# Bidirectional selective-scan (Mamba) block with conditioned normalisation and gated MLP

A Trainium2 kernel in raw Bass, and a series of changes to it. Each change is traced through the code, then its result is given.

`main_phase` runs 16 passes (two directions, eight batch pairs) of 128 scan steps: PE forms decay exponents and inputs in PSUM, ACT exponentiates and carries state, DVE scans, Pool forms products, and SP moves scratch data. Beside each pass but the last, generators named `unit` prepare the next pass as numbered jobs, where PE fills a PSUM bank and adds one to `full`, and ACT drains it and adds one to `freed`. `unit(0)` runs whole before the passes on `first_banks[n % 4]`; later units take banks that `job_slots` books by step. `add_up` accumulates scan outputs into `y` in two halves per chunk, `read_y` copies them to `ysb`, and SP stores them. `output_phase` then applies the output projection, the second normalisation and the MLP, with semaphores ordering all engines.

## The inputs

The reference program's inputs, by name, type and shape:

~~~text
x: float32 [16, 256, 256]
cond_1024: float32 [16, 256]
L0_cond_adaln_mamba_w: float32 [256, 768]
L0_cond_adaln_mamba_b: float32 [768]
L0_cond_adaln_mlp_w: float32 [256, 768]
L0_cond_adaln_mlp_b: float32 [768]
L0_cond_mlp_w1: float32 [256, 512]
L0_cond_mlp_w2: float32 [256, 512]
L0_cond_mlp_w3: float32 [512, 256]
L0_cond_fwd_in_w: float32 [256, 1024]
L0_cond_fwd_xproj_w: float32 [512, 640]
L0_cond_fwd_dt_bias: float32 [512]
L0_cond_fwd_A_log: float32 [512, 64]
L0_cond_fwd_D: float32 [512]
L0_cond_fwd_out_w: float32 [512, 256]
L0_cond_bwd_in_w: float32 [256, 1024]
L0_cond_bwd_xproj_w: float32 [512, 640]
L0_cond_bwd_dt_bias: float32 [512]
L0_cond_bwd_A_log: float32 [512, 64]
L0_cond_bwd_D: float32 [512]
L0_cond_bwd_out_w: float32 [512, 256]
~~~

## The kernel

This version passes the check below. Parts that the changes do not touch are left out, as marked.

~~~python
import concourse.bass as bass
from concourse import mybir
from contextlib import ExitStack
fp32 = mybir.dt.float32
bf16 = mybir.dt.bfloat16
ALU = mybir.AluOpType
ACT = mybir.ActivationFunctionType
BATCH, SEQ, DM = 16, 256, 256
COND = 256
DI, DS = 512, 64
MLP = 512
EPS = 1e-5
P = 128
CB = 2
CH = BATCH // CB
T = CB * SEQ
TB = T // P
MB = DM // P
CK = COND // P
JB = DI // P
DIRS = 2
PASSES = DIRS * CH
TC = 32
NCH = SEQ // TC
TT = 16
NTB = TC // TT
RT = 4
SPN = P // TT
STEPS = RT // 2 * SPN
SD = 2 * TT
QT = 4
QG = TC // QT
JP = NCH * STEPS
PAIRS = JP // 2
PW = DI + 2 * DS
SHIFT1, SCALE1, GATE1, SHIFT2, SCALE2, GATE2 = (MB * k for k in range(6))
NMOD = 6 * MB
def hold(sp, count, sem, value):
    sp.wait_ge(sem, value)
    sp.sem_inc(count, 1)
def identity_matrix(pool, tile, made, n):
    pool.memset(tile, 1.0).then_inc(made, 1)
    pool.wait_ge(made, n + 1)
    pool.affine_select(out=tile, in_=tile, compare_op=ALU.is_equal, fill=0.0, base=0,
                       pattern=[[-1, P]], channel_multiplier=1).then_inc(made, 1)
def main_phase(nc, x, cond, w_mod, b_mod, w_in, w_xp, dt_bias, a_log, mod, scr):
    ctx = ExitStack()
    with ctx:
        def sb(name, shape, dt=fp32):
            return ctx.enter_context(nc.sbuf_tensor(name, shape, dt))
        def pb(name, shape):
            return ctx.enter_context(nc.psum_tensor(name, shape, fp32))
        def sem(name):
            return ctx.enter_context(nc.semaphore(name))
        NDA, NPR, NDD, NM, NDT = 4, 4, 5, 4, 3
        QR = P // RT
        COLS = SD * TC
        H = COLS // 2
        HALF = STEPS // 2
        HALVES = PASSES * NCH * 2
# ... lines 61 to 133 left out
        summed = sem("b_summed")
        y_read = sem("b_y_read")
        y_stored = [sem(f"b_y_stored{n}") for n in range(2)]
        mod_loaded = sem("b_mod_loaded")
# ... lines 138 to 153 left out
        bent = sem("b_bent")
        logged = sem("b_logged")
        nd_made = sem("b_nd_made")
        dt_made = sem("b_dt_made")
        u_made = sem("b_u_made")
        xs_stored = [sem(f"b_xs_stored{n}") for n in range(JB)]
        sz_stored = [sem(f"b_sz_stored{n}") for n in range(JB)]
        dt_stored = [sem(f"b_dt_stored{n}") for n in range(JB)]
        ut_stored = [sem(f"b_ut_stored{n}") for n in range(2)]
        c_stored = sem("b_c_stored")
        b_stored = sem("b_b_stored")
        SCAN0, EXP0, DIAG0, CW0, Y0, CARRY0 = 32, 4, 16, 4, 1, 4
        U_DMAS, B_DMAS, D_DMAS, C_DMAS, F_DMAS = RT * NTB, RT * NTB, RT * CB, CB, 2 * CB
        CSTEPS = JP - STEPS
        SILUS = 2 * JB
        XZ_JOB = (0, 2, 4, 6, 8, 24, 27, 29)
        DT_JOB = (10, 13, 16, 20)
        BC_JOB = (12, 15)
        UT_JOB = (18, 22, 23, 26)
        BT_JOB, UNIT_JOBS = 19, 31
        XZ_SLOT = ((0, 2), (4, 6), (8, 10), (12, 14), (16, 18), (86, 88), (98, 100), (104, 106))
        DT_SLOT, DT_SPAN = (22, 38, 54, 70), 3
        BC_SLOT, BC_SPAN = (32, 48), 3
        UT_SLOT, UT_SPAN = (64, 80, 82, 96), (2, 2, 1, 1)
        BT_SLOT = 66
        TURN_SLOT = (112, 116)
        STAT_AT = {32: 0, 34: 1, 36: 2, 38: 3}
        AGGR_AT = {40: 0, 42: 1, 44: 2, 46: 3}
        def first_job(q):
            return MB + q * UNIT_JOBS + q // DIRS * MB
        def turn_job(c):
            return first_job(c * DIRS) - MB
        def job_slots(q):
            base, at = first_job(q), {}
            for i in range(SILUS):
                for b in range(CB):
                    at[XZ_SLOT[i][b]] = (base + XZ_JOB[i] + b, 1)
            for j in range(JB):
                for b in range(CB):
                    at[DT_SLOT[j] + 4 * b] = (base + DT_JOB[j] + b, DT_SPAN)
                at[UT_SLOT[j]] = (base + UT_JOB[j], UT_SPAN[j])
            for b in range(CB):
                at[BC_SLOT[b]] = (base + BC_JOB[b], BC_SPAN)
# ... lines 197 to 204 left out
            def give(what, until):
                n = min(range(NDT), key=lambda b: free_at[b])
                bank[what], before[what] = n, held_by[n]
                free_at[n], held_by[n] = until, what
# ... lines 209 to 219 left out
        def job_bank(n):
            return first_banks[n % 4] if n < first_job(1) else e[bank_of["job", n]]
        def scanned_to(p, j):
            return p * JP + (j + 1 + SCAN0)
        def exped_to(p, unit):
            return p * (2 * JP) + (unit + 1 + EXP0)
        def carried_to(p, j):
            return p * CSTEPS + (j - STEPS + 1 + CARRY0)
        def hin_to(p, j):
            return p * CSTEPS + (j - STEPS + 1 + CARRY0)
        def loaded_to(p, c, dmas):
            return p * (NCH // 2 * dmas * 16) + (c // 2 + 1) * dmas * 16
        def place(j):
            c, k = divmod(j, STEPS)
            return c, k, k % 2, k // 2
        def wait_steps(n):
            for _ in range(n):
                yield
        with nc.Block() as block:
            @block.sync
            def _(sp):
                def load_x(c):
                    sp.dma_start(xn[:, :, :], x[c * CB:(c + 1) * CB, :, :].rearrange("b (h p) m -> p (b h) m", p=P)
                                 ).then_inc(x_loaded, 16)
                def load_win(q):
                    sp.dma_start(win[:, :, :], w_in[q % DIRS].rearrange("(k p) n -> p k n", p=P)).then_inc(win_loaded, 16)
                def load_wxp(q):
                    sp.dma_start(wxp[:, :, :], w_xp[q % DIRS].rearrange("(k p) n -> p k n", p=P)).then_inc(wxp_loaded, 16)
                def unit(q):
                    base = first_job(q)
                    def channels(what, j):
                        return scr[what][q, j * P:(j + 1) * P, :]
                    def put_xs(j):
                        hold(sp, sp_passed, silu_made, q * SILUS + j + 1)
                        sp.dma_start(channels("xs", j), xs[:, j, :]).then_inc(xs_stored[j], 16)
                    def put_sz(j):
                        hold(sp, sp_passed, silu_made, q * SILUS + JB + j + 1)
                        sp.dma_start(channels("sz", j), sd[:, j, :]).then_inc(sz_stored[j], 16)
                    def put_dt(j):
                        hold(sp, sp_passed, dt_made, q * JB + j + 1)
                        sp.dma_start(channels("dt", j), sd[:, j, :]).then_inc(dt_stored[j], 16)
                    def put_ut(j):
                        hold(sp, sp_passed, freed, base + UT_JOB[j] + 1)
                        rows = scr["ut"][q].rearrange("(k p) n -> p k n", p=P)
                        sp.dma_start(rows[:, :, j * P:(j + 1) * P], uT[:, j % 2, :, :]).then_inc(ut_stored[j % 2], 16)
                    if q % DIRS == 0 and q // DIRS + 1 < CH:
                        hold(sp, sp_passed, full, turn_job(q // DIRS) + MB)
                        load_x(q // DIRS + 1)
                    put_xs(0)
                    yield
                    for j in range(1, JB):
                        put_xs(j)
                    yield
                    put_sz(0)
                    put_dt(0)
                    yield
                    hold(sp, sp_passed, freed, base + BC_JOB[CB - 1] + 1)
                    sp.dma_start(scr["c"][q], bc[DS:2 * DS, :]).then_inc(c_stored, 16)
                    put_dt(1)
                    yield
                    put_ut(0)
                    hold(sp, sp_passed, freed, base + BT_JOB + 1)
                    sp.dma_start(scr["b"][q].rearrange("(k p) n -> p k n", p=P),
                                 bt[:, :, :, :, :].rearrange("p b h e s -> p (b h) (e s)")).then_inc(b_stored, 16)
                    put_dt(2)
                    yield
                    put_ut(1)
                    if q + 1 < PASSES:
                        hold(sp, sp_passed, full, base + DT_JOB[JB - 1] + CB)
                        load_wxp(q + 1)
                    put_ut(2)
                    put_dt(3)
                    yield
                    put_ut(3)
                    put_sz(1)
                    put_sz(2)
                    if q + 1 < PASSES:
                        hold(sp, sp_passed, full, base + UNIT_JOBS)
                        load_win(q + 1)
                    put_sz(3)
                    yield
                def load(p, c):
# ... lines 302 to 306 left out
                    for r in range(RT):
                        for v in range(NTB):
                            sp.dma_start(ur[r * QR:(r + 1) * QR, n, v, :], rows[r][c][v]).then_inc(u_loaded[n], 16)
                    if not first:
                        hold(sp, sp_passed, dd_made, p * PAIRS + ((c - 2) * (STEPS // 2) + STEPS // 2 + DIAG0))
# ... lines 312 to 320 left out
                    for r in range(RT):
                        for v in range(NTB):
                            sp.dma_start(bw[r * QR:(r + 1) * QR, n, v, :], rows[c][v]).then_inc(b_loaded[n], 16)
                    if not first:
                        hold(sp, sp_passed, cw_made, p * (NCH * CB) + ((c - 1) * CB + CW0))
                    first_b = scr["b"][p].rearrange("(b q t) s -> b q t s", b=CB, q=NCH)
                    first_u = scr["ut"][p].rearrange("(b q t) d -> b q t d", b=CB, q=NCH)
                    for b in range(CB):
# ... lines 329 to 331 left out
                        sp.dma_start(u0[half, n, :, :, :].rearrange("p k v d -> p (k v d)"),
                                     first_u[b][c][0:1].broadcast_to((DS, DI))).then_inc(f_loaded[n], 16)
                    rows = scr["c"][p].rearrange("s (b t) -> b s t", b=CB)
                    for b in range(CB):
                        sp.dma_start(cr[b * DS:(b + 1) * DS, n, :, :].rearrange("p q g -> p (q g)"),
                                     rows[b][:, c * TC:(c + 1) * TC]).then_inc(c_loaded[n], 16)
                def store(g):
                    hold(sp, sp_passed, y_read, 4 * (g + 1) + Y0)
                    sp.dma_start(scr["y"][g], ysb[:, g % 2, :]).then_inc(y_stored[g % 2], 16)
# ... lines 341 to 387 left out
            def _(pool):
                identity_matrix(pool, ident[:], made, 0)
                for n in range(2):
                    pool.memset(cw[:, n, :, :], 0.0).then_inc(made, 1)
                pool.memset(bt[:, :, :, :, :], 0.0).then_inc(made, 1)
                pool.memset(less[:, :], -1.0).then_inc(made, 1)
# ... lines 394 to 398 left out
                def variance(c):
                    pool.wait_ge(summary, c * TB + TB)
                    nc.gpsimd.tensor_scalar(rstd[:, :], mv[:, :, 1], EPS, None, ALU.add).then_inc(veps_made, 1)
                def normalise(c, t):
                    pool.wait_ge(rstd_made, c + 1)
                    nc.gpsimd.tensor_scalar(xn[:, t, :], xn[:, t, :], mv[:, t, 0:1], rstd[:, t:t + 1],
                                            ALU.subtract, ALU.mult).then_inc(xn_made, 1)
                def times_sigmoid(q, i):
                    m = q * SILUS + i
                    dst = xs[:, i, :] if i < JB else sd[:, i - JB, :]
                    pool.wait_ge(raised, m + 1)
                    nc.gpsimd.tensor_tensor(dst, dst, th[:, i % 2, :], ALU.mult).then_inc(silu_made, 1)
                def difference(q, j):
                    m = q * JB + j
                    pool.wait_ge(logged, m + 1)
                    nc.gpsimd.tensor_tensor(ey[:, :], wy[:, :], ey[:, :], ALU.subtract).then_inc(nd_made, 1)
                def correction(q, j):
                    m = q * JB + j
                    pool.wait_ge(nd_made, 2 * m + 1)
                    nc.gpsimd.tensor_tensor(ln[:, :], ln[:, :], ey[:, :], ALU.subtract).then_inc(nd_made, 1)
                def sum_dt(q, j):
                    m = q * JB + j
                    pool.wait_ge(nd_made, 2 * m + 2)
                    if j == 0:
                        pool.wait_ge(sz_stored[j], (q + 1) * 16)
                    elif q:
                        pool.wait_ge(sz_stored[j], q * 16)
                    nc.gpsimd.tensor_tensor(sd[:, j, :], pre[:, m % 2, :], ln[:, :], ALU.add).then_inc(dt_made, 1)
                def times_x(q, j):
                    pool.wait_ge(dt_made, q * JB + j + 1)
                    if j >= 2:
                        pool.wait_ge(full, first_job(q) + UT_JOB[j - 2] + 1)
                    nc.gpsimd.tensor_tensor(us[:, j % 2, :], sd[:, j, :], xs[:, j, :], ALU.mult).then_inc(u_made, 1)
                def unit(q):
                    c = q // DIRS + 1
                    norm_next = q % DIRS == 1 and q + 1 < PASSES
                    for i in range(JB + 1):
                        yield
                        times_sigmoid(q, i)
                        yield from wait_steps(3)
                    yield from wait_steps(9)
                    for j in range(JB):
                        difference(q, j)
                        yield from wait_steps(2)
                        if norm_next and j == 1:
                            variance(c)
                        elif norm_next and j >= 2:
                            normalise(c, 2 * j - 4)
                        yield from wait_steps(2)
                        correction(q, j)
                        yield from wait_steps(2)
                        if norm_next and j >= 2:
                            normalise(c, 2 * j - 3)
                        yield from wait_steps(2)
                        sum_dt(q, j)
                        yield from wait_steps(4)
                        times_x(q, j)
                        yield from wait_steps(4 if j + 1 < JB else 2)
                    times_sigmoid(q, JB + 1)
                    yield from wait_steps(7)
                    times_sigmoid(q, JB + 2)
                    yield from wait_steps(6)
                    times_sigmoid(q, JB + 3)
                variance(0)
                for t in range(TB):
                    normalise(0, t)
                for _ in unit(0):
                    pass
                pool.wait_ge(masked, 3)
                def turn_dt(p, i):
                    c, v = divmod(i, STEPS // 2)
                    if v == 0:
                        pool.wait_ge(d_loaded[c % 2], loaded_to(p, c, D_DMAS))
                    pool.wait_ge(scanned, scanned_to(p, 2 * (i - NDD) + 1))
                    nc.gpsimd.tensor_tensor(dd[:, (p * PAIRS + i) % NDD, :, :], dr[:, c % 2, v:v + 1, :].broadcast_to((P, TT, TC)),
# ... lines 474 to 483 left out
                def spread_c(p, c):
# ... lines 485 to 489 left out
                    for b in range(CB):
                        first = b * QG
                        last = first + (QG - 1) * (QR + 1) + 1
                        nc.gpsimd.tensor_tensor(cw[:, n, :, first:last:QR + 1], cr[:, n, :, :],
                                                hmask[:, b:b + 1].unsqueeze(2).broadcast_to((P, QT, QG)), ALU.mult).then_inc(cw_made, 1)
                def first_inputs(p, c, k):
                    pool.wait_ge(f_loaded[c % 2], loaded_to(p, c, F_DMAS))
                    some = u0[:, c % 2, 2 * k:2 * k + 2, :, :].rearrange("p k v d -> p (k v d)")
                    nc.gpsimd.tensor_tensor(some, some, b0[:, c % 2, :].broadcast_to((P, DI // 2)), ALU.mult).then_inc(u0_made, 1)
                    if k:
                        pool.wait_ge(u0_made, 2 * (p * (NCH - 1) + c))
                def carry_in(p, j):
                    c, k, kp, v = place(j)
                    pool.wait_ge(e0_done, p * (2 * CSTEPS) + 2 * (j - STEPS + 1))
                    pool.wait_ge(scanned, scanned_to(p, j - STEPS))
                    nc.gpsimd.tensor_tensor(hm[:, j % NM, :, :].rearrange("p h d -> p (h d)"),
                                            e0[:, j % NM, :, :].rearrange("p h d -> p (h d)"),
                                            hs[:, v, :, TC - 1, kp], ALU.mult).then_inc(hm_made, 1)
                    pool.wait_ge(hm_made, p * CSTEPS + (j - STEPS + 1))
                    pool.wait_ge(carried, carried_to(p, j - NM))
                    nc.gpsimd.tensor_tensor(hin[:, j % NM, :, :], hm[:, j % NM, :, :],
                                            u0[:, c % 2, 2 * kp:2 * kp + 2, v, :], ALU.add).then_inc(hin_made, 1)
                def ahead(p, i, turn, last):
                    if i < PAIRS:
                        turn(p, i)
                    elif not last:
                        turn(p + 1, i - PAIRS)
# ... lines 517 to 536 left out
                for p in range(PASSES):
                    one_pass(p, p == PASSES - 1, unit(p + 1) if p + 1 < PASSES else wait_steps(0))
            @block.scalar
            def _(act):
# ... lines 541 to 544 left out
                def root(c):
                    act.wait_ge(veps_made, c + 1)
                    nc.scalar.activation(rstd[:, :], rstd[:, :], ACT.Ln).then_inc(root_ln, 1)
                    act.wait_ge(root_ln, c + 1)
                    nc.scalar.activation(rstd[:, :], rstd[:, :], ACT.Exp, scale=-0.5).then_inc(rstd_made, 1)
# ... lines 550 to 564 left out
                def take_xz(q, i, b):
# ... lines 566 to 578 left out
                    if m >= 2:
                        act.wait_ge(silu_made, m - 1)
                    nc.scalar.activation(th[:, i % 2, cols], job_bank(n)[:, 0:SEQ], ACT.Tanh, scale=0.5).then_inc(freed, 1)
                def plus_one(q, i):
                    act.wait_ge(freed, first_job(q) + XZ_JOB[i] + CB)
                    nc.scalar.activation(th[:, i % 2, :], th[:, i % 2, :], ACT.Identity, bias=1.0).then_inc(raised, 1)
                def take_dt(q, j, b):
# ... lines 586 to 594 left out
                    nc.scalar.activation(pre[:, m % 2, cols], job_bank(n)[:, 0:SEQ], ACT.Relu, bias=bias)
                    nc.scalar.activation(ey[:, cols], job_bank(n)[:, 0:SEQ], ACT.Abs, bias=bias).then_inc(freed, 1)
                def log_part(q, j):
                    m = q * JB + j
# ... lines 599 to 610 left out
                def take_ut(q, j):
                    n = first_job(q) + UT_JOB[j]
                    act.wait_ge(full, n + 1)
                    done = q * 2 + j // 2
                    if done:
                        act.wait_ge(ut_stored[j % 2], done * 16)
                    nc.scalar.activation(uT[:, j % 2, :, :].rearrange("p t d -> p (t d)"), job_bank(n)[:, :],
                                         ACT.Copy).then_inc(freed, 1)
                def take_bc(q, b):
                    n = first_job(q) + BC_JOB[b]
                    act.wait_ge(full, n + 1)
                    if q:
                        act.wait_ge(c_stored, q * 16)
                    nc.scalar.activation(bc[:, b * SEQ:(b + 1) * SEQ], job_bank(n)[:, 0:SEQ], ACT.Copy).then_inc(freed, 1)
                def take_bt(q):
                    n = first_job(q) + BT_JOB
                    act.wait_ge(full, n + 1)
                    if q:
                        act.wait_ge(b_stored, q * 16)
                    half = TB // CB * DS
                    for b in range(CB):
                        last = nc.scalar.activation(bt[:, b, :, b, :], job_bank(n)[:, b * half:(b + 1) * half]
                                                    .rearrange("p (t s) -> p t s", s=DS), ACT.Copy)
                    last.then_inc(freed, 1)
                def unit(q):
                    c = q // DIRS + 1
                    norm_next = q % DIRS == 1 and q + 1 < PASSES
                    nc.scalar.preload_act_table_set("exp_and_others")
                    for i in range(JB + 1):
                        take_xz(q, i, 0)
                        yield from wait_steps(2)
                        take_xz(q, i, 1)
                        yield
                        plus_one(q, i)
                        yield
                    yield from wait_steps(2)
                    for j in range(JB):
                        yield from wait_steps(2)
                        take_dt(q, j, 0)
                        yield from wait_steps(4)
                        take_dt(q, j, 1)
                        if j == 0:
                            nc.scalar.preload_act_table_set("natural_log_exp_and_others")
                        logs = log_part(q, j)
                        for _ in range(4):
                            yield
                            next(logs, None)
                        yield
                        if j >= 2:
                            take_ut(q, j - 2)
                        yield
                        if j < CB:
                            take_bc(q, j)
                        elif j == 2:
                            take_bt(q)
                        else:
                            take_ut(q, 2)
                        yield from wait_steps(2)
                        if norm_next and j == 1:
                            root(c)
                        yield from wait_steps(2)
                    nc.scalar.preload_act_table_set("exp_and_others")
                    for i in range(JB + 1, SILUS):
                        take_xz(q, i, 0)
                        yield from wait_steps(2)
                        take_xz(q, i, 1)
                        yield
                        plus_one(q, i)
                        if i == JB + 1:
                            yield from wait_steps(7)
                            take_ut(q, 3)
                            yield from wait_steps(2)
                        elif i == JB + 2:
                            yield from wait_steps(3)
                        else:
                            yield from wait_steps(5)
                    if norm_next:
                        for k in range(MB):
                            yield from modulate(c, k)
                            yield from wait_steps(2)
                act.wait_ge(made, 6)
                act.wait_ge(dtb_loaded, 16 * DIRS)
                root(0)
                act.wait_ge(mod_done, 1)
                for k in range(MB):
                    for _ in modulate(0, k):
                        pass
                for _ in unit(0):
                    pass
# ... lines 700 to 702 left out
                def decay(p, j):
                    c, k, kp, v = place(j)
                    act.wait_ge(scanned, scanned_to(p, j - NDA))
                    if c:
                        act.wait_ge(hin_made, hin_to(p, j - NM))
                    for h in range(2):
                        src = e[bank_of["e", 2 * (p * JP + j) + h]][:, :].rearrange("p (d t) -> p d t", t=TC)
                        act.wait_ge(e_done[2 * (1 - kp) + h], p * (JP // 2) + (j // 2 + 1))
                        if c:
                            nc.scalar.activation(e0[:, j % NM, h, :], src[:, :, 0], ACT.Exp).then_inc(e0_done, 1)
                        nc.scalar.activation(dA[:, j % NDA, h, :, 1:TC], src[:, :, 1:TC], ACT.Exp).then_inc(exp_done, 1)
                def read_y(half):
                    g, f = divmod(half, 2)
                    act.wait_ge(summed, QT * (half + 1))
                    if g >= 2:
                        act.wait_ge(y_stored[g % 2], g // 2 * 16)
                    mine = slice(f * (SPN // 2), (f + 1) * (SPN // 2))
                    dst = ysb[:, g % 2, :].rearrange("p (k h v d) -> p k v h d", k=2, h=2, v=SPN)
                    src = y[:, :].rearrange("p (v h d k) -> p k v h d", k=2, h=2, v=SPN)
                    for kp in range(2):
                        nc.scalar.activation(dst[:, kp, mine], src[:, kp, mine], ACT.Copy).then_inc(y_read, 1)
                def put_carry(p, j):
                    c, k, kp, v = place(j)
                    act.wait_ge(hin_made, hin_to(p, j))
                    for h in range(2):
                        act.wait_ge(u_done[2 * kp + h], p * (JP // 2) + (j // 2 + 1))
                    nc.scalar.activation(u[:, j % 2, :, 0:H:TC], hin[:, j % NM, :, :], ACT.Copy).then_inc(carried, 1)
                def one_pass(p, last, side):
                    for j in range(JP):
                        half = (p * JP + j) // HALF
                        if j >= STEPS:
                            put_carry(p, j)
                        if j + 2 < JP:
                            decay(p, j + 2)
                        elif not last:
                            decay(p + 1, j + 2 - JP)
                        if j % HALF == 0 and half >= 2:
# ... lines 740 to 743 left out
                for p in range(PASSES):
                    one_pass(p, p == PASSES - 1, unit(p + 1) if p + 1 < PASSES else wait_steps(0))
                read_y(HALVES - 2)
                read_y(HALVES - 1)
            @block.vector
            def _(dve):
# ... lines 750 to 755 left out
                def aggregate(c, t):
                    dve.wait_ge(counted, c * TB + t + 1)
                    nc.vector.bn_aggr(mv[:, t, :], stats[:, t, :]).then_inc(summary, 1)
# ... lines 759 to 766 left out
                for k in range(NMOD):
                    one = 1.0 if k in (SCALE1, SCALE1 + 1, SCALE2, SCALE2 + 1) else 0.0
                    last = nc.vector.tensor_scalar(mod[:, k, :], u[:, 0, 0, k * BATCH:(k + 1) * BATCH],
                                                   bmod[:, k:k + 1], one, ALU.add, ALU.add)
# ... lines 771 to 784 left out
                def scan(p, j):
# ... lines 786 to 790 left out
                    for h in range(2):
                        dve.wait_ge(u_done[2 * kp + h], p * (JP // 2) + (j // 2 + 1))
                    if c:
                        dve.wait_ge(carried, carried_to(p, j))
# ... lines 795 to 808 left out
            def _(pe):
# ... lines 810 to 836 left out
                def project_xz(q, i, b):
                    n = first_job(q) + XZ_JOB[i] + b
                    bank_free(n)
                    for k in range(MB):
                        last = nc.tensor.matmul(job_bank(n)[:, 0:SEQ], win[:, k, i * P:(i + 1) * P],
                                                hT[:, q % DIRS, k, b * SEQ:(b + 1) * SEQ], start=(k == 0), stop=(k == MB - 1))
                    last.then_inc(full, 1)
                def project(n, cols, b, gap):
                    bank_free(n)
                    for k in range(JB):
                        ins = nc.tensor.matmul(job_bank(n)[:, 0:SEQ], wxp[:, k, cols], xs[:, k, b * SEQ:(b + 1) * SEQ],
                                               start=(k == 0), stop=(k == JB - 1))
                        if k == 1:
                            yield from wait_steps(gap)
                    ins.then_inc(full, 1)
                def project_dt(q, j, b):
                    if j == 0 and b == 0:
                        pe.wait_ge(wxp_loaded, (q + 1) * 16)
                        pe.wait_ge(silu_made, q * SILUS + JB)
                    yield from project(first_job(q) + DT_JOB[j] + b, slice(j * P, (j + 1) * P), b, DT_SPAN - 1)
                def project_bc(q, b):
                    yield from project(first_job(q) + BC_JOB[b], slice(DI, PW), b, BC_SPAN - 1)
                def turn_b(q):
                    n = first_job(q) + BT_JOB
                    bank_free(n)
                    pe.wait_ge(freed, first_job(q) + BC_JOB[CB - 1] + 1)
                    for t in range(TB):
                        last = nc.tensor.transpose(job_bank(n)[:, t * DS:(t + 1) * DS], bc[0:DS, t * P:(t + 1) * P],
                                                   ident[0:DS, 0:DS])
                    last.then_inc(full, 1)
                def turn_inputs(q, j):
                    n = first_job(q) + UT_JOB[j]
                    bank_free(n)
                    pe.wait_ge(u_made, q * JB + j + 1)
                    for t in range(TB):
                        last = nc.tensor.transpose(job_bank(n)[:, t * P:(t + 1) * P], us[:, j % 2, t * P:(t + 1) * P], ident[:])
                    last.then_inc(full, 1)
                def unit(q):
                    pe.wait_ge(win_loaded, (q + 1) * 16)
                    pe.wait_ge(freed, turn_job(q // DIRS) + MB)
                    for i in range(JB + 1):
                        for b in range(CB):
                            project_xz(q, i, b)
                            yield from wait_steps(2)
                    yield from wait_steps(2)
                    for j in range(JB):
                        yield from project_dt(q, j, 0)
                        yield from wait_steps(2)
                        yield from project_dt(q, j, 1)
                        yield from wait_steps(4)
                        if j < CB:
                            yield from project_bc(q, j)
                        elif j == 2:
                            turn_inputs(q, 0)
                            yield from wait_steps(2)
                            turn_b(q)
                        else:
                            turn_inputs(q, 1)
                            yield from wait_steps(2)
                            turn_inputs(q, 2)
                        yield from wait_steps(4)
                    for i in range(JB + 1, SILUS):
                        project_xz(q, i, 0)
                        yield from wait_steps(2)
                        project_xz(q, i, 1)
                        if i == JB + 1:
                            yield from wait_steps(8)
                            turn_inputs(q, 3)
                            yield from wait_steps(2)
                        elif i == JB + 2:
                            yield from wait_steps(4)
                        else:
                            yield from wait_steps(6)
                    if q % DIRS and q + 1 < PASSES:
                        for k in range(MB):
                            turn_x(q // DIRS + 1, k)
                            yield from wait_steps(4)
                for k in range(MB):
                    turn_x(0, k)
                for _ in unit(0):
                    pass
                pe.wait_ge(freed, first_job(1))
                pe.wait_ge(mod_done, 1)
                pe.wait_ge(a_done, CB)
                def row(r):
                    return slice(r * QR, (r + 1) * QR)
                def inject(p, j, h, tb):
                    c, k, kp, v = place(j)
                    r = 2 * kp + h
                    dst = u[:, j % 2, h, :].rearrange("p (d w t) -> p d w t", w=NTB, t=TT)
                    ins = nc.tensor.matmul(dst[:, :, tb, :], bw[row(r), c % 2, tb, :], ud[row(r), j // 2 % NPR, tb, :, :],
                                           start=(tb == 0), stop=(tb == NTB - 1), tile_position=(r * QR, 0),
                                           skip_group_check=True)
                    if tb == NTB - 1:
                        ins.then_inc(u_done[r], 1)
                def exponent(p, j, h):
                    c, k, kp, v = place(j)
                    r = 2 * (1 - kp) + h
                    what = ("e", 2 * (p * JP + j) + h)
                    if bank_before[what]:
                        free_bank(bank_before[what])
                    nc.tensor.matmul(e[bank_of[what]][:, :], aw[row(r), p % DIRS, v, :, :].rearrange("p b s -> p (b s)"),
                                     dd[row(r), (p * PAIRS + j // 2) % NDD, :, :].rearrange("p d t -> p (d t)"),
                                     start=True, stop=True, tile_position=(r * QR, 0), skip_group_check=True
                                     ).then_inc(e_done[r], 1)
                def diagonals_ready(p, j):
                    if j % 2 == 0:
                        pe.wait_ge(dd_made, p * PAIRS + (j // 2 + 1 + DIAG0))
                def add_up(half, g):
                    G, f = divmod(half, 2)
                    n = G % 2
                    cols = slice(f * (DI // 2), (f + 1) * (DI // 2))
                    if g == 0:
                        pe.wait_ge(cw_made, CB * (G + 1) + CW0)
                        pe.wait_ge(scanned, HALF * (half + 1) + SCAN0)
                        pe.wait_ge(y_read, 2 * half + Y0)
                    for q in range(QT):
                        ins = nc.tensor.matmul(y[q * QR:(q + 1) * QR, cols], cw[:, n, q, g * QR:(g + 1) * QR],
                                               hs[:, f * (SPN // 2):(f + 1) * (SPN // 2), :, q * QG + g, :],
                                               start=(g == 0), stop=(g == QG - 1),
                                               tile_position=(0, q * QR), skip_group_check=True)
                        if g == QG - 1:
                            ins.then_inc(summed, 1)
                def step(p, j, last):
                    c, k, kp, v = place(j)
                    half = (p * JP + j) // HALF
                    then = (p, j + 2) if j + 2 < JP else None if last else (p + 1, j + 2 - JP)
                    if then:
                        diagonals_ready(*then)
                    if k == 0:
                        pe.wait_ge(b_loaded[c % 2], loaded_to(p, c, B_DMAS))
                    if j % 2 == 0:
                        pe.wait_ge(ud_made, p * PAIRS + (j // 2 + 1 + DIAG0))
# ... lines 970 to 979 left out
                def one_pass(p, last, side):
                    for j in range(JP):
                        step(p, j, last)
                        next(side, None)
# ... lines 984 to 987 left out
                for p in range(PASSES):
                    one_pass(p, p == PASSES - 1, unit(p + 1) if p + 1 < PASSES else wait_steps(0))
                for g in range(QG):
                    add_up(HALVES - 1, g)
def output_phase(nc, x, w_out, w1, w2, w3, d_skip, mod, scr, out):
    ctx = ExitStack()
    with ctx:
        def sb(name, shape, dt=fp32):
            return ctx.enter_context(nc.sbuf_tensor(name, shape, dt))
        def sem(name):
            return ctx.enter_context(nc.semaphore(name))
# ... lines 999 to 1025 left out
        bank = [ctx.enter_context(nc.psum_tensor(f"c_bank{n}", [P, T], fp32)) for n in range(8)]
        OF, OB, XT, MEAN, VAR, FRONT_JOBS = 0, 2, 4, 6, 7, 8
        UP, DOWN, OUT, BACK_JOBS = 0, 8, 10, 12
        front_bank = (0, 1, 2, 3, 4, 5, 6, 7)
        Y_BANK = 4
# ... lines 1031 to 1057 left out
        NY = DIRS * JB
        Y_ORDER = [((1 - d) * JB + k, d, k) for d in (1, 0) for k in range(JB)]
        Y_DMAS = TB + 2
        def front_job(f, n):
            return f * FRONT_JOBS + (n + 1)
        def back_job(b, n):
            return b * BACK_JOBS + (n + 1)
        with nc.Block() as block:
# ... lines 1066 to 1074 left out
            def _(sp):
# ... lines 1076 to 1084 left out
                def load_x(f):
                    sp.dma_start(xt[:, :, :], x[bass.ds(f * CB, CB), :, :]
                                 .rearrange("b (h p) m -> p (b h) m", p=P)).then_inc(x_loaded, 16)
# ... lines 1088 to 1094 left out
                for dst, src in ((w1s, w1), (w2s, w2), (w3s, w3)):
                    sp.dma_start(dst[:, :, :], src.rearrange("(k p) n -> p k n", p=P)).then_inc(mlp_loaded, 16)
                with sp.Fori(0, CH - 1) as c:
                    hold(sp, sp_passed, gated, c * NY + JB)
# ... lines 1099 to 1104 left out
            def _(pe):
# ... lines 1106 to 1117 left out
                def front_products(f):
# ... lines 1119 to 1128 left out
                    for m in range(MB):
# ... lines 1130 to 1132 left out
                        last.then_inc(front_full, 1)
                def over_channels(src, n):
                    for m in range(MB):
                        last = nc.tensor.matmul(bank[front_bank[n]][:, :], mean_w[:], src[:, m, :],
# ... lines 1137 to 1190 left out
            def _(act):
# ... lines 1192 to 1196 left out
                def silu(b, j):
                    act.wait_ge(back_full, back_job(b, UP + 2 * j))
                    nc.scalar.activation(gate[:, j, :], bank[back_bank[UP + 2 * j]][:, :], ACT.Silu).then_inc(silu_done, 1)
                def square(f):
                    act.wait_ge(xc_done, f + 1)
                    nc.scalar.activation(sq[:, :, :], xc[:, :, :], ACT.Square).then_inc(sq_done, 1)
                def root(f):
                    act.wait_ge(rv_done, f + 1)
                    nc.scalar.activation(rs[:, :], rv[:, :], ACT.Sqrt).then_inc(rs_done, 1)
                def keep_x1(f):
                    act.wait_ge(x1_done, f + 1)
                    nc.scalar.activation(x1_held[:, :, :], x1[:, :, :], ACT.Copy).then_inc(x1_kept, 1)
                def store(b):
                    act.wait_ge(stored, (b + 1) * 16)
                    for e in range(2):
                        act.wait_ge(back_full, back_job(b, OUT + e))
                        nc.scalar.activation(ot[:, 2 * e:2 * e + 2, :],
                                             bank[back_bank[OUT + e]][:, :].rearrange("p (t m) -> p t m", t=2),
                                             ACT.Copy).then_inc(copied, 1)
                    act.wait_ge(copied, b * 2 + 3)
                    act.dma_start(out[bass.ds(b * CB, CB), :, :].rearrange("b (h p) m -> p (b h) m", p=P),
# ... lines 1218 to 1239 left out
            def _(dve):
                LINKS = 3
                chain = [0]
                def link(ins, f):
                    chain[0] += 1
                    ins.then_inc(order, 1)
                    dve.wait_ge(order, f * LINKS + ((chain[0] - 1) % LINKS + 1))
                def per_batch(ap, b):
                    return ap[:, b * SEQ:(b + 1) * SEQ]
# ... lines 1249 to 1333 left out
def build(nc, a, out):
    scr = {k: nc.dram_tensor("scratch_" + k, [PASSES, DI, T], fp32).ap() for k in ("xs", "sz", "dt")}
    scr["ut"] = nc.dram_tensor("scratch_ut", [PASSES, T, DI], fp32).ap()
    scr["y"] = nc.dram_tensor("scratch_y", [PASSES * NCH, P, DI], fp32).ap()
    scr["b"] = nc.dram_tensor("scratch_b", [PASSES, T, CB * DS], fp32).ap()
    scr["c"] = nc.dram_tensor("scratch_c", [PASSES, DS, T], fp32).ap()
    both = lambda name: [a[f"L0_cond_{d}_{name}"] for d in ("fwd", "bwd")]
    with nc.sbuf_tensor("mod", [P, NMOD, BATCH], fp32) as mod:
# ... lines 1342 to 1346 left out
def kernel(**inputs):
# ... lines 1348 to 1353 left out
    for name, value in inputs.items():
        v = _np.ascontiguousarray(value)
        arrays[f"in_{name}"] = v
        args[name] = nc.dram_tensor(f"in_{name}", v.shape, _mybir.dt.from_np(v.dtype), kind="ExternalInput").ap()
    out = nc.dram_tensor("out", (BATCH, SEQ, DM), fp32, kind="ExternalOutput").ap()
# ... lines 1359 to 1362 left out
~~~

## The check

Each version is built for the chip and then run in the instruction-level simulator with its race detector on. The run must end, and the outputs must be finite and agree with the reference within bounds. A version can fail by a data race (a PSUM bank conflict among them), a semaphore race, a deadlock, NaN or inf, wrong values, a read of memory that it has not written, or a refusal by the build. The simulator fills memory that was never written with NaN and refuses most reads of bytes that still belong to an earlier tile.

## Change 1, to the kernel above

~~~diff
--- before.py
+++ after.py
@@ -166,15 +166,15 @@
         U_DMAS, B_DMAS, D_DMAS, C_DMAS, F_DMAS = RT * NTB, RT * NTB, RT * CB, CB, 2 * CB
         CSTEPS = JP - STEPS
         SILUS = 2 * JB
-        XZ_JOB = (0, 2, 4, 6, 8, 24, 27, 29)
+        XZ_JOB = (0, 2, 4, 6, 8, 24, 26, 29)
         DT_JOB = (10, 13, 16, 20)
         BC_JOB = (12, 15)
-        UT_JOB = (18, 22, 23, 26)
+        UT_JOB = (18, 22, 23, 28)
         BT_JOB, UNIT_JOBS = 19, 31
         XZ_SLOT = ((0, 2), (4, 6), (8, 10), (12, 14), (16, 18), (86, 88), (98, 100), (104, 106))
         DT_SLOT, DT_SPAN = (22, 38, 54, 70), 3
         BC_SLOT, BC_SPAN = (32, 48), 3
-        UT_SLOT, UT_SPAN = (64, 80, 82, 96), (2, 2, 1, 1)
+        UT_SLOT, UT_SPAN = (64, 80, 84, 102), (2, 2, 1, 1)
         BT_SLOT = 66
         TURN_SLOT = (112, 116)
         STAT_AT = {32: 0, 34: 1, 36: 2, 38: 3}
@@ -432,11 +432,12 @@
                 def unit(q):
                     c = q // DIRS + 1
                     norm_next = q % DIRS == 1 and q + 1 < PASSES
+                    yield
                     for i in range(JB + 1):
                         yield
                         times_sigmoid(q, i)
                         yield from wait_steps(3)
-                    yield from wait_steps(9)
+                    yield from wait_steps(10)
                     for j in range(JB):
                         difference(q, j)
                         yield from wait_steps(2)
@@ -455,7 +456,7 @@
                         times_x(q, j)
                         yield from wait_steps(4 if j + 1 < JB else 2)
                     times_sigmoid(q, JB + 1)
-                    yield from wait_steps(7)
+                    yield from wait_steps(8)
                     times_sigmoid(q, JB + 2)
                     yield from wait_steps(6)
                     times_sigmoid(q, JB + 3)
@@ -664,8 +665,10 @@
                         elif j == 2:
                             take_bt(q)
                         else:
+                            yield from wait_steps(2)
                             take_ut(q, 2)
-                        yield from wait_steps(2)
+                        if j + 1 < JB:
+                            yield from wait_steps(2)
                         if norm_next and j == 1:
                             root(c)
                         yield from wait_steps(2)
@@ -677,11 +680,11 @@
                         yield
                         plus_one(q, i)
                         if i == JB + 1:
-                            yield from wait_steps(7)
+                            yield from wait_steps(9)
+                        elif i == JB + 2:
+                            yield
                             take_ut(q, 3)
                             yield from wait_steps(2)
-                        elif i == JB + 2:
-                            yield from wait_steps(3)
                         else:
                             yield from wait_steps(5)
                     if norm_next:
@@ -892,19 +895,19 @@
                             turn_b(q)
                         else:
                             turn_inputs(q, 1)
-                            yield from wait_steps(2)
+                            yield from wait_steps(4)
                             turn_inputs(q, 2)
-                        yield from wait_steps(4)
+                        yield from wait_steps(4 if j + 1 < JB else 2)
                     for i in range(JB + 1, SILUS):
                         project_xz(q, i, 0)
                         yield from wait_steps(2)
                         project_xz(q, i, 1)
                         if i == JB + 1:
-                            yield from wait_steps(8)
+                            yield from wait_steps(10)
+                        elif i == JB + 2:
+                            yield from wait_steps(2)
                             turn_inputs(q, 3)
                             yield from wait_steps(2)
-                        elif i == JB + 2:
-                            yield from wait_steps(4)
                         else:
                             yield from wait_steps(6)
                     if q % DIRS and q + 1 < PASSES:
~~~

The change renumbers the jobs so that the second of the last three XZ projections precedes the fourth UT transpose, moves `UT_SLOT` entries, and shifts the waits in the Pool, ACT and PE `unit` generators. Two things are to be checked: whether PE and ACT both handle jobs in number order, so `full` and `freed` counts name the right job, and whether the slots in `job_slots` match PE's issue steps.

After jobs 24 and 25, PE issues the `project_xz` pair of `i == JB + 2`, numbered 26 and 27 by `XZ_JOB`, then `turn_inputs(q, 3)`, numbered 28 by `UT_JOB`, then 29 and 30. ACT's `take_xz` and `take_ut(q, 3)` calls run in the same sequence. Matmuls complete in program order and ScalarE's queue is strict FIFO (the Trainium skill, "PSUM — Partial Sum Buffer"), so a count of n + 1 names job n. `plus_one(q, 6)` asks for `first_job(q)` + 28, which covers 26 and 27; `put_ut(3)` asks for + 29, which covers 28.

PE's `one_pass` advances the side once per step. `turn_inputs(q, 1)` falls at 80, `turn_inputs(q, 2)` at 84, the next pair at 86 and 88, then 98 and 100, `turn_inputs(q, 3)` at 102, and 104 and 106. `UT_SLOT` holds 80, 84, 102 and `XZ_SLOT` the rest; no other entry uses 84 or 102.

Pool's `times_x` for `j` of 2 and 3 moves from yields 73 and 89 to 75 and 91. Its readers move from 82 and 96 to 84 and 102, so neither gap shrinks, and `pe.wait_ge(u_made, q * JB + j + 1)` still orders each read.

Verdict: it passes the check.

Result: the version passed the check.

## Change 2, to the kernel above

~~~diff
--- before.py
+++ after.py
@@ -900,11 +900,11 @@
                         yield from wait_steps(2)
                         project_xz(q, i, 1)
                         if i == JB + 1:
-                            yield from wait_steps(8)
+                            yield from wait_steps(10)
+                        elif i == JB + 2:
+                            yield from wait_steps(2)
                             turn_inputs(q, 3)
                             yield from wait_steps(2)
-                        elif i == JB + 2:
-                            yield from wait_steps(4)
                         else:
                             yield from wait_steps(6)
                     if q % DIRS and q + 1 < PASSES:
~~~

The change moves PE's `turn_inputs(q, 3)` from after the `project_xz` pair of `i == JB + 1` to after that of `i == JB + 2`, leaving job numbers, slots and ACT's order alone. Two things are to be checked: whether each `full` count ACT waits for implies that the job it names has been written, and whether `bank_free` still protects each bank under PE's new order.

PE now issues jobs 24, 25, then the `project_xz` pair of `i == JB + 2`, still 27 and 28, then `turn_inputs(q, 3)`, still 26 by `UT_JOB`. ACT still calls `take_ut(q, 3)` straight after 25. In `unit(0)`, `first_job` adds two to each number. `full` is 28 after job 25; the pair makes it 29 and 30, and the transposes 31. `take_ut(0, 3)` has n = 28, so `act.wait_ge(full, n + 1)` asks for 29, which `project_xz(0, 6, 0)` supplies.

ACT then reads all 512 columns of `first_banks[28 % 4]`, while PE's transposes into that bank wait at `pe.wait_ge(u_made, q * JB + j + 1)`. The count ACT took names another bank, so read and write are unordered, a collision by the Trainium skill ("PSUM — Partial Sum Buffer").

For `bank_free`, job 28's bank was last held by job 24. ACT drains in number order, so a count naming job 24 stays right but cannot cover job 28's own reader. Later passes also write at step 102 a bank booked at slot 96 for one step; `unit(0)` comes first.

Verdict: it fails with a data race.

Result: the version failed with a data race.

~~~text
PsumBankConflict: PSUM bank conflict (core 0): PE WRITE(b_ex0) and the earlier Activation READ(b_ex0) both use PSUM bank 4, partitions 0-31, and nothing orders them: the earlier instruction is Activation instruction #80 and engine PE is only synchronized with Activation instructions through #76. Two engines may not access one 2048-byte PSUM bank within the same 32-partition quadrant at the same time, reads included and whether or not their bytes overlap (here partitions 0-127 on Activation and 0-127 on PE): the bank is one single-ported RAM per partition and the hardware does not arbitrate. On trn2 the NEFF runs to completion and NRT reports TRAINIUM_NC_ERROR_TYPE_PSUM_COLLISION (NRT_EXEC_COMPLETED_WITH_ERR, code 1004), a colliding read can return corrupted data and a colliding Activation or DVE write is mostly dropped; measured for every pairing of a PE write, an Activation read or write and a DVE read or write in one block, clean across quadrants and across banks. Order the two with a semaphore wait, or put them on different banks. (neuron-cc's scheduler fences such pairs, in a pass concourse does not run; Tile serializes the accesses to each PSUM bank.)
[cut]
~~~

## Change 3, on top of change 1

~~~diff
--- before.py
+++ after.py
@@ -948,13 +948,12 @@
                 def add_up(half, g):
                     G, f = divmod(half, 2)
                     n = G % 2
-                    cols = slice(f * (DI // 2), (f + 1) * (DI // 2))
                     if g == 0:
                         pe.wait_ge(cw_made, CB * (G + 1) + CW0)
                         pe.wait_ge(scanned, HALF * (half + 1) + SCAN0)
                         pe.wait_ge(y_read, 2 * half + Y0)
                     for q in range(QT):
-                        ins = nc.tensor.matmul(y[q * QR:(q + 1) * QR, cols], cw[:, n, q, g * QR:(g + 1) * QR],
+                        ins = nc.tensor.matmul(y[q * QR:(q + 1) * QR, 0:DI // 2], cw[:, n, q, g * QR:(g + 1) * QR],
                                                hs[:, f * (SPN // 2):(f + 1) * (SPN // 2), :, q * QG + g, :],
                                                start=(g == 0), stop=(g == QG - 1),
                                                tile_position=(0, q * QR), skip_group_check=True)
~~~

The change makes `add_up` accumulate both halves into the first `DI // 2` columns of `y`, while `read_y` is left as printed. Two things are to be checked: whether the `y_read` wait in `add_up` covers every copy of the previous half before its columns are overwritten, and whether the columns `src[:, kp, mine]` selects for each `f` are those `add_up` wrote for that half.

`read_y` adds two to `y_read` per half, one per `kp`. `add_up(half, 0)` waits for `2 * half + Y0` with `Y0` = 1; since `add_up(0, 0)` itself waits for 1, that one count predates the halves. For half 1 the value is 3, so both copies of half 0 are complete. They cannot be replaced by copies of half 1, because `read_y(1)` waits for `summed` at 8 and only four increments come from half 0. Reusing the columns is therefore ordered.

In `read_y`, `y[:, :]` has 512 columns split as `(v h d k)` with `v` = 8, `h` = 2, `d` = 16, `k` = 2, so each `v` spans 64 columns. `mine` is `v` 0 to 3 for `f` = 0, columns 0 to 255, and `v` 4 to 7 for `f` = 1, columns 256 to 511. `add_up` now targets `0:DI // 2`, columns 0 to 255, for both values of `f`.

At half 1, `summed` reaches 8 with the new sums in columns 0 to 255. `read_y(1)` then copies `src[:, kp, mine]` from columns 256 to 511, which the accumulation has never written.

Verdict: it reads memory that it has not written, or goes out of bounds.

Result: the version read memory that it had not written, or went out of bounds.

~~~text
RuntimeError: Attempt to read data for psum tensor b_y (id: 5) accessed memory that's uninitialized
~~~
